# A change to a kernel

A Trainium2 kernel in raw Bass. Each change is traced through the code before it is run; then its result is given, and at the end why.

## The inputs

From the reference program:

~~~python
kernel_name = 'mk_prb_d1_jaxref_r4_a3a1dd'
~~~

The reference program's inputs, by name, type and shape:

~~~text
L0_attn_x: float32 [2, 2048, 256]
L0_attn_Wqk_t: float32 [256, 256]
L0_attn_Wv_t: float32 [256, 256]
L0_attn_Wo_t: float32 [256, 256]
L0_attn_tau_t: float32 [16, 1, 1]
L0_attn_Wqk_c: float32 [256, 256]
L0_attn_Wv_c: float32 [256, 256]
L0_attn_Wo_c: float32 [256, 256]
L0_attn_tau_c: float32 [8, 1, 1]
L0_attn_ln1_w: float32 [256]
L0_attn_ln1_b: float32 [256]
L0_attn_ln2_w: float32 [256]
L0_attn_ln2_b: float32 [256]
L0_attn_gamma1: float32 [256]
L0_attn_gamma2: float32 [256]
L0_ffn_router_W: float32 [256, 8]
L0_ffn_router_b: float32 [8]
L0_ffn_W1: float32 [8, 256, 1024]
L0_ffn_b1: float32 [8, 1024]
L0_ffn_W2: float32 [8, 1024, 256]
L0_ffn_b2: float32 [8, 256]
~~~

## The kernel

This version passes the check below. Parts that the changes do not touch are left out, as marked.

~~~python
from contextlib import ExitStack
import numpy as np
import concourse.bass as bass
from concourse import mybir
F32 = mybir.dt.float32
BF16 = mybir.dt.bfloat16
I32 = mybir.dt.int32
U32 = mybir.dt.uint32
ALU = mybir.AluOpType
# ... lines 10 to 17 stand in the diff
        return
    eng.wait_ge(sem, value)
def apart(eng):
    eng.nop(nofuse=True)
def build(nc, x, Wqk_t, Wv_t, Wo_t, tau_t, Wqk_c, Wv_c, Wo_c, tau_c, ln1_w, ln1_b, ln2_w, ln2_b,
          gamma1, gamma2, router_W, router_b, W1, b1, W2, b2, out):
    NB, S, D = x.shape
    H = tau_t.shape[0]
    CH = tau_c.shape[0]
    DH = D // H
    CD = D // CH
    NE, _, F = W1.shape
    KC = D // P
    FC = F // P
    TOK = NB * S
    TILES = TOK // P
    TB = S // P
    GT = 4
    GROUPS = TILES // GT
    GN = GT * P
    GB = GROUPS // NB
    HC = P // DH
    SLOT_TILES = (TOK - NE) // P + NE
# ... lines 41 to 44 left out
    xt = x.rearrange("b (t p) d -> p (b t) d", p=P)
    outt = out.rearrange("b (t p) d -> p (b t) d", p=P)
# ... lines 47 to 50 left out
    xn_rows = nc.dram_tensor("xn_rows", [P, TILES, D], F32).ap()
    b1_cols = nc.dram_tensor("b1_cols", [NE, P, FC], F32).ap()
    with ExitStack() as ctx:
        def sb(name, shape, dt=F32):
            return ctx.enter_context(nc.sbuf_tensor(name, shape, dt))
        def sem(name):
            return ctx.enter_context(nc.semaphore(name))
        ps = ctx.enter_context(nc.psum_tensor("ps", [P, 8, 512], F32))
        XNW = sb("XNW", [P, 3 * 2 * KC * F])
        XN = XNW[:, 0:TILES * D].rearrange("p (t d) -> p t d", t=TILES)
# ... lines 61 to 65 left out
        YG = Vflat[:, 0:TILES * D].rearrange("p (t d) -> p t d", t=TILES)
        ident = sb("ident", [P, P])
# ... lines 68 to 72 left out
        woc = sb("woc", [P, KC, D])
        wvcT = sb("wvcT", [P, KC, D])
# ... lines 75 to 79 left out
        g2r = sb("g2r", [P, D])
        tau_e = sb("tau_e", [P, NB * H])
        tauc = sb("tauc", [P, KC])
        ones = sb("ones", [P, P])
        blockones = sb("blockones", [P, P])
        diag = sb("diag", [P, CD])
        gate = sb("gate", [P, TILES])
# ... lines 87 to 89 left out
        mv1 = sb("mv1", [P, 2, GT, 2])
        mv2 = sb("mv2", [P, 2, GT, 2])
        st1 = sb("st1", [P, 2, GT, 6])
        ve1 = sb("ve1", [P, 2, GT])
        ve2 = sb("ve2", [P, 2, GT])
        rs1 = sb("rs1", [P, 2, GT])
        rs2 = sb("rs2", [P, 2, GT])
        xg = sb("xg", [P, 2, GT, D])
        work = sb("work", [P, 16640])
        def views(area):
            at = [0]
            def take(shape, dt=F32):
                n = int(np.prod(shape))
                words = n if dt == F32 else n // 2
                v = area[:, at[0]:at[0] + words]
                at[0] += words
                assert at[0] <= area.shape[1], at[0]
                if dt != F32:
                    v = v.bitcast(dt)
                if len(shape) > 1:
                    names = "abcdef"[:len(shape)]
                    v = v.rearrange("p (" + " ".join(names) + ") -> p " + " ".join(names),
                                    **{k: s for k, s in zip(names, shape)})
                return v
            return take
        take = views(Aflat[:, :])
# ... lines 116 to 120 left out
        take = views(work[:, :])
# ... lines 122 to 225 left out
        def fill_v(i, hh):
            nc.gpsimd.tensor_copy(scale[:, hh:hh + 1], tau_e[:, bass.ds(2 * i + hh, 1)]).then_inc(scale_set, 1)
# ... lines 228 to 231 left out
        with nc.Block() as block:
            @block.sync
            def _(sp):
                def load_x(G, par):
                    at_least(sp, xn_ready, G - 1)
                    sp.dma_start(xg[:, par], xt[:, bass.ds(G * GT, GT), :]).then_inc(xload[par], 16)
                def keep(G, par):
                    sp.wait_ge(xn_ready, G + 1)
                    sp.dma_start(XN[:, bass.ds(G * GT, GT), :], xng[:, par]).then_inc(xn_kept[par], 16)
                    sp.dma_start(xn_rows[:, bass.ds(G * GT, GT), :], xng[:, par]).then_inc(xn_kept[par], 16)
# ... lines 242 to 290 left out
            def _(pool):
# ... lines 292 to 323 left out
                def rstd1(G, par):
                    pool.wait_ge(var1_ready, G + 1)
                    nc.gpsimd.tensor_tensor(rs1[:, par], ve1[:, par], nhalf[:, :], ALU.pow).then_inc(rstd1_ready, 1)
# ... lines 327 to 329 left out
                def back(G, par):
                    def step(n):
                        pool.wait_ge(pool_step, 3 + 2 * G + n)
                    rows = slice(0, 64)
                    w = wp[rows, par]
                    pool.wait_ge(w_taken, G + 1)
                    nc.gpsimd.tensor_tensor(wr[rows], wf[rows], w[:, 0], ALU.subtract).then_inc(pool_step, 1)
                    step(1)
                    apart(pool)
                    nc.gpsimd.tensor_copy(w[:, 1], wr[rows]).then_inc(pool_step, 1)
                    step(2)
                    nc.gpsimd.tensor_tensor(w[:, 2], wr[rows], w[:, 1], ALU.subtract).then_inc(w_split, 1)
# ... lines 342 to 354 left out
                pool.wait_ge(v_taken, 2 * GB)
# ... lines 356 to 360 left out
            def _(dve):
                def stats_x(G, par):
                    def step(n):
                        dve.wait_ge(stats1_step, G * 2 + n)
                        apart(dve)
# ... lines 366 to 375 left out
                    nc.vector.tensor_scalar(ve1[:, par], mv1[:, par, :, 1], EPS, None, ALU.add).then_inc(var1_ready, 1)
                def make_xn(G, par):
                    def step(n):
                        dve.wait_ge(stats2_step, G * 2 + n)
                        apart(dve)
# ... lines 381 to 397 left out
                    nc.vector.tensor_scalar(ve2[:, par], mv2[:, par, :, 1], EPS, None, ALU.add).then_inc(var2_ready, 1)
# ... lines 399 to 404 left out
                def back(G, par):
                    dve.wait_ge(q_taken, 2 * G + 2)
                    at_least(dve, q_split, G)
                    nc.vector.tensor_tensor(qr, qf, qp[:, par, 0], ALU.subtract).then_inc(rest_ready, 1)
# ... lines 409 to 411 left out
                    nc.vector.tensor_tensor(qp[:, par, 2], qr, qp[:, par, 1], ALU.subtract).then_inc(q_split, 1)
# ... lines 413 to 427 left out
                nc.vector.tensor_scalar(tau_e[:, :], tau_e[:, :], 2.0 * QK_SCALE, None, ALU.mult).then_inc(scales_made, 1)
# ... lines 429 to 434 left out
                dve.wait_ge(router_done, GROUPS)
                nc.vector.tensor_tensor(lg, ps[:, 2, 0:TILES * NE].rearrange("p (t e) -> p t e", e=NE),
                                        rb.unsqueeze(1).broadcast_to([P, TILES, NE]), ALU.add).then_inc(lg_ready, 1)
                back(GROUPS - 1, 1)
                rows, w = slice(0, 64), wp[0:64, 1]
                dve.wait_ge(w_taken, GROUPS)
                dve.wait_ge(w_split, GROUPS - 1)
                nc.vector.tensor_tensor(wr[rows], wf[rows], w[:, 0], ALU.subtract).then_inc(last_w_step, 1)
                dve.wait_ge(last_w_step, 1)
                nc.vector.tensor_copy(w[:, 1], wr[rows]).then_inc(last_w_step, 1)
                dve.wait_ge(last_w_step, 2)
                nc.vector.tensor_tensor(w[:, 2], wr[rows], w[:, 1], ALU.subtract).then_inc(w_split, 1)
            @block.scalar
            def _(act):
                def group(G, par):
                    for k in range(4):
# ... lines 451 to 455 left out
                        if k < 2:
                            nc.scalar.copy(xnT[:, par, k], ps[:, k]).then_inc(tr_taken, 1)
# ... lines 458 to 461 left out
                    for M in range(KC):
                        act.wait_ge(q_ready, 2 * G + M + 1)
# ... lines 464 to 468 left out
                        nc.scalar.copy(qf[:, M], ps[:, 3 + M]).then_inc(q_taken, 1)
# ... lines 470 to 478 left out
                    nc.scalar.copy(wf[0:64], ps[0:64, 7]).then_inc(w_taken, 1)
# ... lines 480 to 486 left out
                nc.scalar.copy(b1T, ps[:, 0, 0:NE * FC]).then_inc(b1_copied, 1)
                nc.scalar.copy(wvcT[:, :, :], ps[:, 1].rearrange("p (a b) -> p a b", a=KC))
            @block.tensor
            def _(pe):
                def turn(G, par):
                    for k in range(4):
                        src = xng if k < 2 else zg
                        if k == 0:
                            pe.wait_ge(xn_ready, G + 1)
                        if k == 2:
                            pe.wait_ge(z_ready, G + 1)
                        at_least(pe, tr_taken, 4 * G + k - 1)
                        for t in range(GT):
                            last = nc.tensor.transpose(ps[:, k % 2, t * P:(t + 1) * P],
                                                       src[:, par, t, (k % 2) * P:(k % 2 + 1) * P], ident[:, :])
                        last.then_inc(tr_ready, 1)
# ... lines 503 to 541 left out
                pe.wait_ge(tr_taken, 4 * GROUPS)
# ... lines 543 to 558 left out
        PAIRS = NB * H // 2
        STEPS = 2 * TB
        FIRST = PAIRS - SLOT_TILES // 3
        assert SLOT_TILES == 3 * (PAIRS - FIRST)
        SUBS = 10
        TILE_DMAS = 5
        AV, Y, RING = 4, 5, 6
# ... lines 566 to 575 left out
        y_taken = sem("y_taken")
# ... lines 577 to 585 left out
        def plan(i, experts):
            steps = []
            for s in range(STEPS):
# ... lines 589 to 597 left out
                if s == TB + 1:
# ... lines 599 to 603 left out
            for uses in uses_by_step:
                for u in uses:
                    table[u] = k
                    k += 1
            return table
# ... lines 609 to 614 stand in the diff
                def load_stack(i, hh):
                    at_least(sp, logits_ready, 2 * (STEPS * (i - 1) + TB * (hh + 1)))
                    fill_stack(sp, i, hh)
                def load_tile(i, tt):
                    n = 3 * (i - FIRST) + tt
                    at_least(sp, y_taken, n - 2)
                    e = sp.value_load(emap[0:1, bass.ds(n, 1)], min_val=0, max_val=NE - 1)
                    def get(dst, src):
                        sp.dma_start(dst, src).then_inc(tile_loaded[tt], 16)
                    get(xs[:, tt], x_slots[bass.ds(n * P, P), :])
                    get(w1s[:, tt], W1[bass.ds(e, 1)].rearrange("e (c p) f -> p (e c) f", p=P))
                    get(b1s[:, tt], b1_cols[bass.ds(e, 1)].rearrange("e p c -> (e p) c"))
                    get(w2s[:, tt], W2[bass.ds(e, 1)].rearrange("e (c p) n -> p (e c) n", p=P))
                    get(b2s[:, tt], b2[bass.ds(e, 1), :].broadcast_to([P, D]))
                sp.wait_ge(zero_made, 1)
                sp.dma_start(x_slots.rearrange("(k p) d -> p k d", p=P),
                             zero.unsqueeze(1).broadcast_to([P, SLOT_TILES, D])).then_inc(slots_zeroed, 16)
# ... lines 632 to 640 left out
                for par in range(2):
                    sp.wait_ge(parts_stored[par], PART_DMAS * 16 * GROUPS // 2)
# ... lines 643 to 647 left out
                sp.wait_ge(scattered, 16 * TILES)
                for tt in range(3):
                    load_tile(FIRST, tt)
                load_stack(FIRST, 0)
                load_stack(FIRST, 1)
                def ahead(i):
                    load_tile(i + 1, 0)
                    load_stack(i + 1, 0)
                    load_tile(i + 1, 1)
                    load_tile(i + 1, 2)
# ... lines 658 to 663 stand in the diff
                    at_least(pool, av_done, STEPS * (i - 1) + TB * (hh + 1))
                    apart(pool)
                    fill_v(i, hh)
                def store_y(i, tt):
                    n = 3 * (i - FIRST) + tt
                    pool.wait_ge(y_taken, n + 1)
                    pool.dma_start(y_slots[bass.ds(n * P, P), :], ysb[:, tt]).then_inc(y_stored[tt], 16)
                pool.wait_ge(routed, 1)
                pool.wait_ge(slots_zeroed, 16)
                for par in range(2):
                    pool.wait_ge(xn_kept[par], 32 * GROUPS // 2)
                for t in range(TILES):
                    if t == TILES // 2:
                        copy_v(1, 0)
                    nc.gpsimd.indirect_dma_start(x_slots, bass.IndirectOffsetOnAxis(ap=pos_u[:, t:t + 1], axis=0),
                                                 XN[:, t], None).then_inc(scattered, 16)
# ... lines 680 to 691 left out
                for tt in range(3):
                    pool.wait_ge(y_stored[tt], 16 * (PAIRS - FIRST))
            @block.scalar
            def _(act):
                def body(i, route=False):
                    for s in range(STEPS):
                        g = STEPS * i + s
                        if route and s == 2:
                            act.wait_ge(logits_shifted, 1)
                            nc.scalar.activation(ex, lg, ACT.Exp).then_inc(logits_exp, 1)
                        if s % TB == 0:
                            act.wait_ge(scale_set, 2 * i + s // TB + 1)
# ... lines 704 to 715 left out
            def _(dve):
                nc.vector.memset(ps[:, AV], 0.0).then_inc(o_cleared, 1)
                def take_o(i, hh):
                    head = 2 * i + hh
                    dve.wait_ge(av_done, TB * (head + 1))
                    nc.vector.tensor_copy(osb[:, hh], ps[:, AV]).then_inc(o_copied, 1)
                def norm(i, experts, use, hh, shift):
# ... lines 723 to 727 left out
                    nc.vector.reciprocal(r, t4[:, :, :, DH]).then_inc(rec_ready, 1)
# ... lines 729 to 733 left out
                def body(i, experts):
                    uses = plan(i, experts)
                    use = use_numbers(uses)
                    for s in range(STEPS):
# ... lines 738 to 741 left out
                        for u in uses[s]:
# ... lines 743 to 748 left out
                            if kind == "x":
                                nc.vector.tensor_copy(xsT[:, a, b], ps[:, bank(i, k), 0:P]).then_inc(ring_taken, 1)
                            else:
                                nc.vector.tensor_scalar(hT[:, b], ps[:, bank(i, k), 0:P], b1s[:, a, b:b + 1], 0.0,
                                                        ALU.add, ALU.max).then_inc(ring_taken, 1)
                        if experts and s < 3 * SUBS and s % SUBS == SUBS - 1:
                            tt = s // SUBS
                            dve.wait_ge(y_ready, 3 * (i - FIRST) + tt + 1)
                            at_least(dve, y_stored[tt], 16 * (i - FIRST))
                            nc.vector.tensor_tensor(ysb[:, tt], ps[:, Y, 0:D], b2s[:, tt], ALU.add).then_inc(y_taken, 1)
                n = [0]
                def mark(ins):
                    n[0] += 1
                    ins.then_inc(dve_route_step, 1)
                    dve.wait_ge(dve_route_step, n[0])
# ... lines 764 to 770 left out
                nc.vector.tensor_tensor(lg, lg, over_experts(mx), ALU.subtract).then_inc(logits_shifted, 1)
# ... lines 772 to 822 left out
            def _(pe):
# ... lines 824 to 853 left out
                def body(i, experts, last_one=False, route=False):
                    uses = plan(i, experts)
                    use = use_numbers(uses)
                    for s in range(STEPS):
# ... lines 858 to 867 left out
                        sub, tt = s % SUBS, s // SUBS
                        for u in uses[s]:
# ... lines 870 to 874 left out
                            elif kind == "x":
                                if b == 0:
                                    pe.wait_ge(tile_loaded[a], 16 * TILE_DMAS * (i - FIRST + 1))
                                nc.tensor.transpose(ps[:, bank(i, k), 0:P], xs[:, a, b * P:(b + 1) * P],
                                                    ident[:, :]).then_inc(ring_ready, 1)
# ... lines 880 to 886 left out
                        if experts and tt < 3 and sub >= 2:
                            c = sub - 2
                            pe.wait_ge(ring_taken, ring_base(i, experts) + use[("h", tt, c)] + 1)
                            if c == 0:
                                at_least(pe, y_taken, 3 * (i - FIRST) + tt)
                            ins = nc.tensor.matmul(ps[:, Y, 0:D], hT[:, c], w2s[:, tt, c],
                                                   start=(c == 0), stop=(c == FC - 1))
                            if c == FC - 1:
                                ins.then_inc(y_ready, 1)
# ... lines 896 to 899 left out
                with pe.Fori(1, FIRST) as i:
                    body(i, False)
                body(FIRST, True)
                with pe.Fori(FIRST + 1, PAIRS - 1) as i:
                    body(i, True)
                body(PAIRS - 1, True, True)
                at_least(pe, ring_taken, ring_base(PAIRS, True) - 1)
                turn_o(PAIRS, 0, 1, -1)
        take = views(work[:, :])
        At = take([2, GT, D])
        AT = take([2, KC, GN])
# ... lines 911 to 932 stand in the diff
        wo_ready = sem("wo_ready")
        x1_ready = sem("x1_ready")
        c_step = sem("c_step")
# ... lines 936 to 988 stand in the diff
                    b, t0 = G // GB, (G % GB) * GT
                    if not isinstance(G, int) or G >= 2:
                        act.wait_ge(ring3_ready, 4 * G - 8)
                    for t in range(GT):
                        last = nc.scalar.copy(
                            At[:, par, t].rearrange("p (h d) -> p h d", h=H),
                            A[:, bass.ds(b * H, H), bass.ds(t0 + t, 1)].rearrange("p h t d -> p (h t) d"))
                    last.then_inc(at_copied, 1)
                def take_at(G, par):
                    for c in range(KC):
                        act.wait_ge(ring3_ready, use_a(G) + c + 1)
                        if c == 0:
                            at_least(act, wo_ready, 2 * (G - 1))
                        nc.scalar.copy(AT[:, par, c], ps[:, c]).then_inc(ring3_taken, 1)
                def take_a2(G, par):
# ... lines 1004 to 1035 stand in the diff
            @block.vector
# ... lines 1037 to 1043 stand in the diff
                    for k in range(2):
                        dve.wait_ge(wo_ready, 2 * G + k + 1)
                        xv = XN[:, bass.ds(G * GT + 2 * k, 2)]
                        nc.vector.tensor_tensor(xv, ps[:, 2 + k].rearrange("p (t d) -> p t d", t=2), xv,
                                                ALU.add).then_inc(x1_ready, 1)
# ... lines 1049 to 1055 stand in the diff
                        last = nc.vector.bn_aggr(mv1[:, par, t], st1[:, par, t])
# ... lines 1057 to 1145 stand in the diff
            @block.tensor
            def _(pe):
                def attn_out(G, par):
                    pe.wait_ge(at_copied, G + 1)
                    for c in range(KC):
                        at_least(pe, ring3_taken, use_a(G) + c - 1)
                        for t in range(GT):
                            last = nc.tensor.transpose(ps[:, c, t * P:(t + 1) * P], At[:, par, t, c * P:(c + 1) * P],
                                                       ident[:, :])
                        last.then_inc(ring3_ready, 1)
                    pe.wait_ge(ring3_taken, use_a(G) + 2)
                    for k in range(2):
                        at_least(pe, x1_ready, 2 * (G - 1) + k + 1)
                        for t in range(2):
                            for c in range(KC):
                                last = nc.tensor.matmul(ps[:, 2 + k, t * D:(t + 1) * D],
                                                        AT[:, par, c, (2 * k + t) * P:(2 * k + t + 1) * P], wo[:, c],
                                                        start=(c == 0), stop=(c == KC - 1))
                        last.then_inc(wo_ready, 1)
                def gram_of(G, par):
                    b = G // GB
                    pe.wait_ge(a2_ready, G + 1)
                    for c in range(KC):
                        pe.wait_ge(ring3_taken, use_a2(G) + c - 1)
                        for t in range(GT):
# ... lines 1171 to 1227 stand in the diff
                    for k in range(2):
                        at_least(pe, fin_taken, 2 * (G - 2) + k + 1)
                        for t in range(2):
                            for c in range(KC):
                                last = nc.tensor.matmul(ps[:, FIN[par] + k, t * D:(t + 1) * D],
                                                        a2s[:, par, c, (2 * k + t) * P:(2 * k + t + 1) * P],
# ... lines 1234 to 1242 stand in the diff
        "tau_t": "L0_attn_tau_t", "Wqk_c": "L0_attn_Wqk_c", "Wv_c": "L0_attn_Wv_c", "Wo_c": "L0_attn_Wo_c",
        "tau_c": "L0_attn_tau_c", "ln1_w": "L0_attn_ln1_w", "ln1_b": "L0_attn_ln1_b", "ln2_w": "L0_attn_ln2_w",
        "ln2_b": "L0_attn_ln2_b", "gamma1": "L0_attn_gamma1", "gamma2": "L0_attn_gamma2",
        "router_W": "L0_ffn_router_W", "router_b": "L0_ffn_router_b", "W1": "L0_ffn_W1", "b1": "L0_ffn_b1",
        "W2": "L0_ffn_W2", "b2": "L0_ffn_b2"}
# ... lines 1248 to 1262 left out
~~~

## The check

Each version is built for the chip and then run in the instruction-level simulator with its race detector on. The run must end, and the outputs must be finite and agree with the reference within bounds. A version can fail by a data race, a semaphore race, a deadlock, NaN or inf, wrong values, a read of memory that it has not written, or a refusal by the build. The simulator fills memory that was never written with NaN and refuses most reads of bytes that still belong to an earlier tile.

## Change 1, to the kernel above

~~~diff
--- before.py
+++ after.py
@@ -10,8 +10,6 @@
 ACT = mybir.ActivationFunctionType
 AX = mybir.AxisListType
 P = 128
-ALG_P = 10
-FIN = (2, 6)
 EPS = 1e-5
 def at_least(eng, sem, value):
     if isinstance(value, int) and value <= 0:
@@ -609,6 +607,8 @@
         def bank(i, k):
             first = 0 if isinstance(i, int) and i == 0 else 1
             return RING + (first + k) % 2
+        x_again = [sem("x_again0"), sem("x_again1")]
+        xn_back = sem("xn_back")
         with nc.Block() as block:
             @block.sync
             def _(sp):
@@ -658,6 +658,13 @@
                     load_stack(i + 1, 1)
                 with sp.Fori(FIRST, PAIRS - 1) as i:
                     ahead(i)
+                for G in (0, 1):
+                    sp.dma_start(xg[:, G], xt[:, G * GT:(G + 1) * GT, :]).then_inc(x_again[G], 16)
+                for tt, groups in ((0, (0, 1, 6, 7)), (1, (2, 3)), (2, (4, 5))):
+                    sp.wait_ge(y_taken, 3 * (PAIRS - 1 - FIRST) + tt + 1)
+                    for G in groups:
+                        at = slice(G * GT, (G + 1) * GT)
+                        sp.dma_start(XN[:, at], xn_rows[:, at]).then_inc(xn_back, 16)
             @block.gpsimd
             def _(pool):
                 def copy_v(i, hh):
@@ -911,22 +918,23 @@
         a2g = take([2, GT, D])
         a2T = take([KC, TOK])
         a2s = At.rearrange("p g t (c n) -> p g (t c n)", c=KC).rearrange("p g (c n) -> p g c n", c=KC)
-        og = a2g
         take_m = views(XN_REST)
         gram = take_m([NB, KC, D])
         t1 = take_m([NB, KC, D])
         rr = take_m([NB, KC, D])
         mb = take_m([NB, KC, D])
-        pblk = take([NB * KC, P])
-        dd = take([NB * KC, CD])
-        dm = take([NB * KC, CD])
-        ll = take([NB * KC, CD])
-        c4 = take([3, NB * KC])
+        pblk = take([NB, KC, P])
+        dd = take([NB, KC, CD])
+        dm = take([NB, KC, CD])
+        ll = take([NB, KC, CD])
+        c4 = take([NB, 3, KC])
+        T_BANK, D_BANK, R_BANK, M_BANK = (6, 5), (7, 7), (4, 4), (6, 5)
+        FIN = (2, 0)
         def use_a(G):
             return 0 if isinstance(G, int) and G == 0 else 4 * G - 2
         def use_a2(G):
             return 4 * G + 2 if isinstance(G, int) and G == GROUPS - 1 else 4 * G + 4
-        gathered = sem("gathered")
+        gathered = [sem("gathered0"), sem("gathered1")]
         at_copied = sem("at_copied")
         ring3_ready = sem("ring3_ready")
         ring3_taken = sem("ring3_taken")
@@ -936,53 +944,63 @@
         var3_ready = sem("var3_ready")
         rstd3_ready = sem("rstd3_ready")
         a2_ready = sem("a2_ready")
+        expert_added = sem("expert_added")
+        x_added = sem("x_added")
         gram_cleared = sem("gram_cleared")
         gram_done = sem("gram_done")
         gram_copied = sem("gram_copied")
-        alg_pe = sem("alg_pe")
-        alg_dve = sem("alg_dve")
+        corner_turned = sem("corner_turned")
+        t_ready = sem("t_ready")
+        t_copied = sem("t_copied")
+        dots_ready = sem("dots_ready")
+        own_ready = sem("own_ready")
+        norms_ready = sem("norms_ready")
+        alg_step = sem("alg_step")
+        alg_shifted = sem("alg_shifted")
         alg_exp = sem("alg_exp")
+        p_ready = sem("p_ready")
+        r_ready = sem("r_ready")
+        r_copied = sem("r_copied")
+        m_ready = sem("m_ready")
+        mb_ready = sem("mb_ready")
         staged = sem("staged")
         fin_ready = sem("fin_ready")
         fin_taken = sem("fin_taken")
-        sum_ready = sem("sum_ready")
-        x_again = [sem("x_again0"), sem("x_again1")]
-        out_stored = [sem("out_stored0"), sem("out_stored1")]
-        f_step = sem("f_step")
-        xn_back = [sem("xn_back0"), sem("xn_back1")]
+        out_stored = sem("out_stored")
         with nc.Block() as block:
             @block.sync
             def _(sp):
                 def load(G, par):
-                    at_least(sp, sum_ready, G - 1)
+                    sp.wait_ge(x_added, G - 1)
                     sp.dma_start(xg[:, par], xt[:, bass.ds(G * GT, GT), :]).then_inc(x_again[par], 16)
-                def store(G, par):
-                    sp.wait_ge(sum_ready, G + 1)
-                    sp.dma_start(outt[:, bass.ds(G * GT, GT), :], og[:, par]).then_inc(out_stored[par], 16)
-                for b in range(NB):
-                    sp.dma_start(XN[:, b * TB:(b + 1) * TB], xn_rows[:, b * TB:(b + 1) * TB]).then_inc(xn_back[b], 16)
-                load(0, 0)
-                load(1, 1)
-                with sp.Fori(0, GROUPS // 2 - 1) as it:
+                def store(G):
+                    sp.wait_ge(fin_taken, 2 * G + 2)
+                    sp.dma_start(outt[:, bass.ds(G * GT, GT), :], XN[:, bass.ds(G * GT, GT)]).then_inc(out_stored, 16)
+                with sp.Fori(1, GROUPS // 2) as it:
                     for par in range(2):
-                        G = 2 * it + par
-                        store(G, par)
-                        load(G + 2, par)
-                store(GROUPS - 2, 0)
-                store(GROUPS - 1, 1)
-                for par in range(2):
-                    sp.wait_ge(out_stored[par], 16 * GROUPS // 2)
+                        load(2 * it + par, par)
+                with sp.Fori(0, GROUPS) as G:
+                    store(G)
+                sp.wait_ge(out_stored, 16 * GROUPS)
             @block.gpsimd
             def _(pool):
                 def rstd(G, par):
                     pool.wait_ge(var3_ready, G + 1)
                     nc.gpsimd.tensor_tensor(rs1[:, par], ve1[:, par], nhalf[:, :], ALU.pow).then_inc(rstd3_ready, 1)
+                def add_x(G, par):
+                    pool.wait_ge(expert_added, G + 1)
+                    pool.wait_ge(x_again[par], 16 * (G // 2) + 16)
+                    xv = XN[:, G * GT:(G + 1) * GT]
+                    nc.gpsimd.tensor_tensor(xv, xv, xg[:, par], ALU.add).then_inc(x_added, 1)
                 for G in range(GROUPS):
                     rstd(G, G % 2)
                     for t in range(G * GT, (G + 1) * GT):
                         nc.gpsimd.indirect_dma_start(YG[:, t], None, y_slots,
                                                      bass.IndirectOffsetOnAxis(ap=pos_u[:, t:t + 1], axis=0)
-                                                     ).then_inc(gathered, 16)
+                                                     ).then_inc(gathered[G % 2], 16)
+                    if G > 0:
+                        add_x(G - 1, (G - 1) % 2)
+                add_x(GROUPS - 1, 1)
             @block.scalar
             def _(act):
                 def stage_a(G, par):
@@ -1004,32 +1022,48 @@
                     for c in range(KC):
                         act.wait_ge(ring3_ready, use_a2(G) + c + 1)
                         nc.scalar.copy(a2T[:, c, bass.ds(G * GN, GN)], ps[:, c]).then_inc(ring3_taken, 1)
-                stage_a(0, 0)
-                take_at(0, 0)
                 def turn(G, par):
                     stage_a(G + 1, 1 - par)
                     take_at(G + 1, 1 - par)
                     take_a2(G, par)
+                def take_gram(b):
+                    act.wait_ge(gram_done, GB * (b + 1))
+                    bank = ps[:, 4 + b].rearrange("p (c n) -> p c n", c=KC)
+                    nc.scalar.copy(gram[:, b, 0], bank[:, 0]).then_inc(gram_copied, 1)
+                    nc.scalar.copy(gram[:, b, 1, P:D], bank[:, 1, P:D])
+                    act.wait_ge(corner_turned, b + 1)
+                    nc.scalar.copy(gram[:, b, 1, 0:P], bank[:, 1, 0:P]).then_inc(gram_copied, 1)
+                def take_t(b):
+                    act.wait_ge(t_ready, b + 1)
+                    nc.scalar.copy(t1[:, b].rearrange("p c n -> p (c n)"), ps[:, T_BANK[b]]).then_inc(t_copied, 1)
+                def exp_of(b):
+                    act.wait_ge(alg_shifted, b + 1)
+                    nc.scalar.activation(ll[:, b], ll[:, b], ACT.Exp).then_inc(alg_exp, 1)
+                def take_r(b):
+                    act.wait_ge(r_ready, b + 1)
+                    nc.scalar.copy(rr[:, b].rearrange("p c n -> p (c n)"), ps[:, R_BANK[b]]).then_inc(r_copied, 1)
+                def stage_f(G, par):
+                    at_least(act, fin_ready, 2 * (G - 1))
+                    nc.scalar.copy(a2s[:, par], a2T[:, :, bass.ds(G * GN, GN)]).then_inc(staged, 1)
+                stage_a(0, 0)
+                take_at(0, 0)
                 turn(0, 0)
                 turn(1, 1)
                 with act.Fori(1, GROUPS // 2 - 1) as it:
                     for par in range(2):
                         turn(2 * it + par, par)
+                take_gram(0)
+                take_t(0)
                 turn(GROUPS - 2, 0)
                 take_a2(GROUPS - 1, 1)
-                act.wait_ge(gram_done, GROUPS)
-                nc.scalar.copy(gram.rearrange("p b c n -> p b (c n)"), ps[:, 4:6]).then_inc(gram_copied, 1)
-                act.wait_ge(alg_pe, 1)
-                nc.scalar.copy(t1.rearrange("p b c n -> p b (c n)"), ps[:, 6:8]).then_inc(gram_copied, 1)
-                act.wait_ge(alg_exp, 1)
-                nc.scalar.activation(ll, ll, ACT.Exp).then_inc(gram_copied, 1)
-                act.wait_ge(alg_pe, 4)
-                nc.scalar.copy(rr.rearrange("p b c n -> p b (c n)"), ps[:, 6:8]).then_inc(gram_copied, 1)
-                def stage_f(G, par):
-                    at_least(act, fin_ready, 2 * (G - 1))
-                    nc.scalar.copy(a2s[:, par], a2T[:, :, bass.ds(G * GN, GN)]).then_inc(staged, 1)
+                take_gram(1)
+                exp_of(0)
+                take_t(1)
+                take_r(0)
                 stage_f(0, 0)
                 stage_f(1, 1)
+                exp_of(1)
+                take_r(1)
                 with act.Fori(1, GROUPS // 2) as it:
                     for par in range(2):
                         stage_f(2 * it + par, par)
@@ -1037,7 +1071,17 @@
             def _(dve):
                 nc.vector.memset(pblk, 0.0)
                 nc.vector.memset(ps[:, 4:6], 0.0).then_inc(gram_cleared, 1)
-                def normed(G, par):
+                rows = [P, GT, D]
+                def tile(v, G, t):
+                    return v[:, bass.ds(G * GT + t, 1)].rearrange("p a d -> p (a d)")
+                def add_expert(G, par):
+                    dve.wait_ge(gathered[par], 16 * GT * (G // 2) + 16 * GT)
+                    for t in range(GT):
+                        last = nc.vector.scalar_tensor_tensor(tile(XN, G, t), tile(YG, G, t),
+                                                              gate[:, bass.ds(G * GT + t, 1)], tile(XN, G, t),
+                                                              ALU.mult, ALU.add)
+                    last.then_inc(expert_added, 1)
+                def normed(G, par, first=False):
                     def step(n):
                         dve.wait_ge(c_step, 4 * G + n)
                         apart(dve)
@@ -1049,7 +1093,7 @@
                     dve.wait_ge(x1_ready, 2 * G + 2)
                     apart(dve)
                     for t in range(GT):
-                        last = nc.vector.bn_stats(st1[:, par, t], XN[:, bass.ds(G * GT + t, 1)].rearrange("p a d -> p (a d)"))
+                        last = nc.vector.bn_stats(st1[:, par, t], tile(XN, G, t))
                     last.then_inc(c_step, 1)
                     step(1)
                     for t in range(GT):
@@ -1057,89 +1101,89 @@
                     last.then_inc(c_step, 1)
                     step(2)
                     nc.vector.tensor_scalar(ve1[:, par], mv1[:, par, :, 1], EPS, None, ALU.add).then_inc(var3_ready, 1)
+                    if not first:
+                        add_expert(G - 1, 1 - par)
                     dve.wait_ge(rstd3_ready, G + 1)
                     at_least(dve, gram_done, G - 1)
                     for t in range(GT):
-                        last = nc.vector.tensor_scalar(a2g[:, par, t], XN[:, bass.ds(G * GT + t, 1)].rearrange("p a d -> p (a d)"),
-                                                       mv1[:, par, t, 0:1], rs1[:, par, t:t + 1],
-                                                       ALU.subtract, ALU.mult)
+                        last = nc.vector.tensor_scalar(a2g[:, par, t], tile(XN, G, t), mv1[:, par, t, 0:1],
+                                                       rs1[:, par, t:t + 1], ALU.subtract, ALU.mult)
                     last.then_inc(c_step, 1)
                     step(3)
-                    rows = [P, GT, D]
                     nc.vector.tensor_tensor(a2g[:, par], a2g[:, par], l2w[:, :].unsqueeze(1).broadcast_to(rows),
                                             ALU.mult).then_inc(c_step, 1)
                     step(4)
                     nc.vector.tensor_tensor(a2g[:, par], a2g[:, par], l2b[:, :].unsqueeze(1).broadcast_to(rows),
                                             ALU.add).then_inc(a2_ready, 1)
-                for b in range(NB):
-                    dve.wait_ge(xn_back[b], 16)
-                for G in (0, 1):
-                    normed(G, G)
-                with dve.Fori(1, GROUPS // 2) as it:
-                    for par in range(2):
-                        normed(2 * it + par, par)
-                BK = NB * KC
                 n = [0]
                 def mark(ins):
                     n[0] += 1
-                    ins.then_inc(alg_dve, 1)
-                    dve.wait_ge(alg_dve, n[0])
+                    ins.then_inc(alg_step, 1)
+                    dve.wait_ge(alg_step, n[0])
                 def wide(v):
-                    return v.unsqueeze(2).broadcast_to([P, BK, CD])
-                dots = ps[:, 0].rearrange("p (k c) -> p k c", k=BK)
-                dve.wait_ge(alg_pe, 2)
-                for r in range(P // CD):
-                    q = slice(r * CD, (r + 1) * CD)
-                    last = nc.vector.tensor_copy(dd[q], dots[q, :, q])
-                mark(last)
-                mark(nc.vector.tensor_tensor(dm, dd, diag[:, :].unsqueeze(1).broadcast_to([P, BK, CD]), ALU.mult))
-                mark(nc.vector.tensor_reduce(c4[:, 0], dm, AX.X, ALU.add))
-                dve.wait_ge(alg_pe, 3)
-                mark(nc.vector.scalar_tensor_tensor(ll, dd, 2.0, ps[:, 1, 0:BK * CD].rearrange("p (k c) -> p k c", k=BK),
-                                                    ALU.mult, ALU.subtract))
-                mark(nc.vector.tensor_tensor(ll, ll, wide(c4[:, 0]), ALU.subtract))
-                for b in range(NB):
-                    for c in range(KC):
-                        last = nc.vector.tensor_scalar(ll[:, b * KC + c], ll[:, b * KC + c], tauc[:, c:c + 1], None, ALU.mult)
-                mark(last)
-                mark(nc.vector.tensor_reduce(c4[:, 1], ll, AX.X, ALU.max))
-                nc.vector.tensor_tensor(ll, ll, wide(c4[:, 1]), ALU.subtract).then_inc(alg_exp, 1)
-                dve.wait_ge(gram_copied, 3)
-                mark(nc.vector.tensor_reduce(c4[:, 2], ll, AX.X, ALU.add))
-                mark(nc.vector.reciprocal(c4[:, 2], c4[:, 2]))
-                for r in range(P // CD):
-                    q = slice(r * CD, (r + 1) * CD)
-                    last = nc.vector.tensor_tensor(pblk[q, :, q], ll[q], c4[q, 2].unsqueeze(2).broadcast_to([CD, BK, CD]),
-                                                   ALU.mult)
-                mark(last)
-                PB = n[0]
-                assert PB == ALG_P, PB
-                dve.wait_ge(alg_pe, 5)
-                mark(nc.vector.tensor_tensor(mb.rearrange("p b c n -> p (b c) n"),
-                                             ps[:, 2:4].rearrange("p b (c n) -> p (b c) n", c=KC),
-                                             g2r[:, :].unsqueeze(1).broadcast_to([P, BK, D]), ALU.mult))
+                    return v.unsqueeze(2).broadcast_to([P, KC, CD])
+                def own_dots(b):
+                    dots = ps[:, D_BANK[b], 0:KC * P].rearrange("p (k c) -> p k c", k=KC)
+                    dve.wait_ge(dots_ready, b + 1)
+                    for r in range(P // CD):
+                        q = slice(r * CD, (r + 1) * CD)
+                        last = nc.vector.tensor_copy(dd[q, b], dots[q, :, q])
+                    mark(last)
+                    nc.vector.tensor_tensor(dm[:, b], dd[:, b], diag[:, :].unsqueeze(1).broadcast_to([P, KC, CD]),
+                                            ALU.mult).then_inc(own_ready, 1)
+                    dve.wait_ge(own_ready, b + 1)
+                    mark(nc.vector.tensor_reduce(c4[:, b, 0], dm[:, b], AX.X, ALU.add))
+                def shifted_logits(b):
+                    l = ll[:, b]
+                    dve.wait_ge(norms_ready, b + 1)
+                    mark(nc.vector.scalar_tensor_tensor(
+                        l, dd[:, b], 2.0, ps[:, D_BANK[b], KC * P:KC * (P + CD)].rearrange("p (k c) -> p k c", k=KC),
+                        ALU.mult, ALU.subtract))
+                    mark(nc.vector.tensor_tensor(l, l, wide(c4[:, b, 0]), ALU.subtract))
+                    mark(nc.vector.tensor_tensor(l, l, wide(tauc[:, :]), ALU.mult))
+                    mark(nc.vector.tensor_reduce(c4[:, b, 1], l, AX.X, ALU.max))
+                    nc.vector.tensor_tensor(l, l, wide(c4[:, b, 1]), ALU.subtract).then_inc(alg_shifted, 1)
+                def probabilities(b):
+                    l = ll[:, b]
+                    dve.wait_ge(alg_exp, b + 1)
+                    mark(nc.vector.tensor_reduce(c4[:, b, 2], l, AX.X, ALU.add))
+                    mark(nc.vector.reciprocal(c4[:, b, 2], c4[:, b, 2]))
+                    for r in range(P // CD):
+                        q = slice(r * CD, (r + 1) * CD)
+                        last = nc.vector.tensor_tensor(pblk[q, b, :, q], l[q],
+                                                       c4[q, b, 2].unsqueeze(2).broadcast_to([CD, KC, CD]), ALU.mult)
+                    last.then_inc(p_ready, 1)
+                def fold(b):
+                    dve.wait_ge(m_ready, b + 1)
+                    nc.vector.tensor_tensor(mb[:, b], ps[:, M_BANK[b]].rearrange("p (c n) -> p c n", c=KC),
+                                            g2r[:, :].unsqueeze(1).broadcast_to([P, KC, D]), ALU.mult
+                                            ).then_inc(mb_ready, 1)
                 def final(G, par):
-                    def step(k):
-                        dve.wait_ge(f_step, G + k)
-                    at_least(dve, out_stored[par], 16 * (G // 2))
                     for k in range(2):
                         dve.wait_ge(fin_ready, 2 * G + k + 1)
-                        last = nc.vector.tensor_tensor(og[:, par, 2 * k:2 * k + 2],
-                                                       ps[:, FIN[par] + k].rearrange("p (t d) -> p t d", t=2),
-                                                       XN[:, bass.ds(G * GT + 2 * k, 2)], ALU.add)
-                        last.then_inc(fin_taken, 1)
-                    dve.wait_ge(x_again[par], 16 * (G // 2) + 16)
-                    dve.wait_ge(fin_taken, 2 * G + 2)
-                    nc.vector.tensor_tensor(og[:, par], og[:, par], xg[:, par], ALU.add).then_inc(f_step, 1)
-                    step(1)
-                    for t in range(GT):
-                        yv = YG[:, bass.ds(G * GT + t, 1)].rearrange("p a d -> p (a d)")
-                        last = nc.vector.scalar_tensor_tensor(og[:, par, t], yv, gate[:, bass.ds(G * GT + t, 1)],
-                                                              og[:, par, t], ALU.mult, ALU.add)
-                    last.then_inc(sum_ready, 1)
-                dve.wait_ge(gathered, 16 * TILES)
-                for G in (0, 1):
-                    final(G, G)
+                        xv = XN[:, bass.ds(G * GT + 2 * k, 2)]
+                        nc.vector.tensor_tensor(xv, ps[:, FIN[par] + k].rearrange("p (t d) -> p t d", t=2), xv,
+                                                ALU.add).then_inc(fin_taken, 1)
+                dve.wait_ge(xn_back, 16 * GROUPS)
+                normed(0, 0, first=True)
+                normed(1, 1)
+                with dve.Fori(1, GROUPS // 2 - 1) as it:
+                    for par in range(2):
+                        normed(2 * it + par, par)
+                normed(GROUPS - 2, 0)
+                own_dots(0)
+                normed(GROUPS - 1, 1)
+                shifted_logits(0)
+                add_expert(GROUPS - 1, 1)
+                probabilities(0)
+                own_dots(1)
+                fold(0)
+                shifted_logits(1)
+                probabilities(1)
+                dve.wait_ge(x_added, GROUPS)
+                final(0, 0)
+                final(1, 1)
+                fold(1)
                 with dve.Fori(1, GROUPS // 2) as it:
                     for par in range(2):
                         final(2 * it + par, par)
@@ -1171,57 +1215,52 @@
                             last = nc.tensor.transpose(ps[:, c, t * P:(t + 1) * P], a2g[:, par, t, c * P:(c + 1) * P],
                                                        ident[:, :])
                         last.then_inc(ring3_ready, 1)
+                    bank = ps[:, bass.ds(4 + b, 1)]
                     for t in range(GT):
-                        for M in range(KC):
-                            last = nc.tensor.matmul(ps[:, bass.ds(4 + b, 1), M * D:(M + 1) * D].rearrange("p a n -> p (a n)"),
-                                                    a2g[:, par, t, M * P:(M + 1) * P], a2g[:, par, t],
-                                                    start=False, stop=False, skip_group_check=True)
+                        nc.tensor.matmul(bank[:, :, 0:D].rearrange("p a n -> p (a n)"),
+                                         a2g[:, par, t, 0:P], a2g[:, par, t],
+                                         start=False, stop=False, skip_group_check=True)
+                        last = nc.tensor.matmul(bank[:, :, D + P:2 * D].rearrange("p a n -> p (a n)"),
+                                                a2g[:, par, t, P:D], a2g[:, par, t, P:D],
+                                                start=False, stop=False, skip_group_check=True)
                     last.then_inc(gram_done, 1)
-                pe.wait_ge(gram_cleared, 1)
-                attn_out(0, 0)
-                def turn(G, par):
-                    attn_out(G + 1, 1 - par)
-                    gram_of(G, par)
-                turn(0, 0)
-                turn(1, 1)
-                with pe.Fori(1, GROUPS // 2 - 1) as it:
-                    for par in range(2):
-                        turn(2 * it + par, par)
-                turn(GROUPS - 2, 0)
-                gram_of(GROUPS - 1, 1)
-                pe.wait_ge(gram_copied, 1)
-                for b in range(NB):
+                def corner(b):
+                    pe.wait_ge(gram_copied, 2 * b + 1)
+                    nc.tensor.transpose(ps[:, 4 + b, D:D + P], gram[:, b, 0, P:D], ident[:, :]).then_inc(corner_turned, 1)
+                def product_t(b):
+                    pe.wait_ge(gram_copied, 2 * b + 2)
                     for M in range(KC):
                         for c in range(KC):
-                            last = nc.tensor.matmul(ps[:, 6 + b, M * D:(M + 1) * D], gram[:, b, c, M * P:(M + 1) * P],
+                            last = nc.tensor.matmul(ps[:, T_BANK[b], M * D:(M + 1) * D], gram[:, b, c, M * P:(M + 1) * P],
                                                     wqkc[:, c], start=(c == 0), stop=(c == KC - 1))
-                last.then_inc(alg_pe, 1)
-                pe.wait_ge(gram_copied, 2)
-                pe.wait_ge(ring3_taken, 4 * GROUPS)
-                for b in range(NB):
+                    last.then_inc(t_ready, 1)
+                def product_dots(b):
+                    pe.wait_ge(t_copied, b + 1)
+                    at_least(pe, alg_shifted, b)
                     for M in range(KC):
                         for c in range(KC):
-                            last = nc.tensor.matmul(ps[:, 0, (b * KC + M) * P:(b * KC + M + 1) * P],
+                            last = nc.tensor.matmul(ps[:, D_BANK[b], M * P:(M + 1) * P],
                                                     wqkc[:, c, M * P:(M + 1) * P], t1[:, b, c, M * P:(M + 1) * P],
                                                     start=(c == 0), stop=(c == KC - 1))
-                last.then_inc(alg_pe, 1)
-                pe.wait_ge(alg_dve, 2)
-                nc.tensor.matmul(ps[:, 1, 0:NB * KC * CD], blockones[:, :], dm.rearrange("p k c -> p (k c)"),
-                                 start=True, stop=True).then_inc(alg_pe, 1)
-                pe.wait_ge(alg_dve, ALG_P)
-                for b in range(NB):
+                    last.then_inc(dots_ready, 1)
+                def product_norms(b):
+                    pe.wait_ge(own_ready, b + 1)
+                    nc.tensor.matmul(ps[:, D_BANK[b], KC * P:KC * (P + CD)], blockones[:, :],
+                                     dm[:, b].rearrange("p k c -> p (k c)"), start=True, stop=True).then_inc(norms_ready, 1)
+                def product_r(b):
+                    pe.wait_ge(p_ready, b + 1)
+                    at_least(pe, r_copied, b)
                     for c in range(KC):
-                        last = nc.tensor.matmul(ps[:, 6 + b, c * D:(c + 1) * D], pblk[:, b * KC + c], woc[:, c],
+                        last = nc.tensor.matmul(ps[:, R_BANK[b], c * D:(c + 1) * D], pblk[:, b, c], woc[:, c],
                                                 start=True, stop=True)
-                last.then_inc(alg_pe, 1)
-                pe.wait_ge(gram_copied, 4)
-                for b in range(NB):
+                    last.then_inc(r_ready, 1)
+                def product_m(b):
+                    pe.wait_ge(r_copied, b + 1)
                     for k in range(KC):
                         for d in range(KC):
-                            last = nc.tensor.matmul(ps[:, 2 + b, k * D:(k + 1) * D], wvcT[:, d, k * P:(k + 1) * P],
+                            last = nc.tensor.matmul(ps[:, M_BANK[b], k * D:(k + 1) * D], wvcT[:, d, k * P:(k + 1) * P],
                                                     rr[:, b, d], start=(d == 0), stop=(d == KC - 1))
-                last.then_inc(alg_pe, 1)
-                pe.wait_ge(alg_dve, ALG_P + 1)
+                    last.then_inc(m_ready, 1)
                 def finals(G, par):
                     b = G // GB
                     pe.wait_ge(staged, G + 1)
@@ -1234,9 +1273,40 @@
                                                         mb[:, bass.ds(b, 1), c].rearrange("p a n -> p (a n)"),
                                                         start=(c == 0), stop=(c == KC - 1))
                         last.then_inc(fin_ready, 1)
-                for G in (0, 1):
-                    finals(G, G)
-                with pe.Fori(1, GROUPS // 2) as it:
+                def turn(G, par):
+                    attn_out(G + 1, 1 - par)
+                    gram_of(G, par)
+                pe.wait_ge(gram_cleared, 1)
+                attn_out(0, 0)
+                turn(0, 0)
+                turn(1, 1)
+                with pe.Fori(1, GROUPS // 2 - 1) as it:
+                    for par in range(2):
+                        turn(2 * it + par, par)
+                corner(0)
+                product_t(0)
+                attn_out(GROUPS - 1, 1)
+                product_dots(0)
+                gram_of(GROUPS - 2, 0)
+                product_norms(0)
+                gram_of(GROUPS - 1, 1)
+                corner(1)
+                product_t(1)
+                product_r(0)
+                product_dots(1)
+                product_m(0)
+                product_norms(1)
+                pe.wait_ge(ring3_taken, 4 * GROUPS)
+                pe.wait_ge(mb_ready, 1)
+                finals(0, 0)
+                product_r(1)
+                finals(1, 1)
+                product_m(1)
+                with pe.Fori(1, GROUPS // NB // 2) as it:
+                    for par in range(2):
+                        finals(2 * it + par, par)
+                pe.wait_ge(mb_ready, 2)
+                with pe.Fori(GROUPS // NB // 2, GROUPS // 2) as it:
                     for par in range(2):
                         finals(2 * it + par, par)
 _INS = {"x": "L0_attn_x", "Wqk_t": "L0_attn_Wqk_t", "Wv_t": "L0_attn_Wv_t", "Wo_t": "L0_attn_Wo_t",
~~~

### Trace

1. Hunks in order.
   - Module constants `ALG_P` and `FIN` go; `FIN = (2, 0)` becomes local.
   - Second block: `x_again` and `xn_back` are created. SP loads xg for groups 0 and 1, then reloads XN in eight DMAs behind `y_taken`.
   - Views: `og` goes; `pblk`, `dd`, `dm`, `ll`, `c4` are indexed by batch. T, D, R and M banks are (6,5), (7,7), (4,4), (6,5).
   - Semaphores: `gathered` is split by parity, and `alg_pe`/`alg_dve` become named ones.
   - Third block SP: `load` waits on `x_added`, `store` reads XN.
   - Pool: `add_x` adds xg into XN.
   - ACT: `take_gram`, `take_t`, `exp_of`, `take_r` per batch.
   - DVE: `add_expert` inside `normed`; algebra per batch; `final` in place.
   - PE: gram without its lower-left corner, `corner(b)` transposes it; products interleaved; `finals` in two loops.

2. Sizes. The groups 0 to 7 give GROUPS = 8, TILES = 32, GT = 4. With KC = 2, D = 256. SUBS = 10 with `c = sub - 2` gives FC = 8, F = 1024. XNW holds 12288 words and XN the first 8192. The reordered views hold the same word counts as before, so there is no growth in `work`.

3. Does the early XN reload overwrite weights still in use? One group is 1024 words and one tile of w1s is 2048. If w1s comes first, groups 0,1 lie in w1s[0], 2,3 in w1s[1], 4,5 in w1s[2], 6,7 in w2s[0], which matches the printed pairs. The lines placing w1s and w2s are left out. `y_taken` for tile tt of the last pair follows `y_ready`, set by the last matmul reading that tile. The xn_rows stores are ordered too: Pool waits `xn_kept` before the scatter and SP waits `scattered`. DVE waits `xn_back` for 16*8 = 128, all eight DMAs. Whether anything aliases xg in the second block is left out.

4. Residual path. `normed(1)` issues `add_expert(0)` after group 0's a2g read was waited for by `step(3)`. `gathered[0]` must reach 64: four DMAs of 16. The gathers of group 2 follow `rstd(2)`, which needs `var3_ready` 3, set after `add_expert(0)` met its wait; two waves never mix. Group 7 waits 64*3+64 = 256, met by groups 1,3,5,7. `add_x(0)` waits `expert_added` 1 and `x_again[0]` 16; the load of group 2 waits `x_added` 1. `final` waits `x_added` 8. The sum is xn plus attention, gate*y, x, and fin, as before. Store G waits `fin_taken` 2G+2. No gap here.

5. Is there a cycle near the end? PE after its loop (G 2..5): `corner(0)` needs `gram_copied` 1; ACT reaches `take_gram(0)` after `take_a2(5)`, and `gram_done` is at least 4. `corner_turned` releases ACT, then `product_t(0)`, `take_t(0)`. ACT `turn(6)` feeds `attn_out(7)`, whose `x1_ready` 13 and 14 come from `normed(6)`. `product_dots(0)` releases `own_dots(0)`, which precedes `normed(7)`; PE has `gram_of(6)`, `product_norms(0)`, `gram_of(7)`. `normed(7)` needs `gram_done` 6, present. ACT then reaches `take_gram(1)`, `exp_of(0)`, `take_t(1)`, `take_r(0)`. `finals(0)` and `(1)` need `staged` 1 and 2, issued before `exp_of(1)`. `product_r(1)` needs `p_ready` 2, from `probabilities(1)` before DVE waits in `final(0)`. `fold(1)` needs `product_m(1)`, which follows `finals(1)`. No cycle.

6. Values. The gram is symmetric. The transpose of `gram[:, b, 0, P:D]` goes to columns D..D+P, which is row block 1, columns 0:P, read by `bank[:, 1, 0:P]`. The transpose may clear has_written bits of bank 4+b, but `gram_done` 4(b+1) says accumulation there is over. `wide(tauc[:, :])` multiplies column c as the old loop did. Norms take columns 256 to 256+2*CD in bank 7, inside one bank for CD up to 128.

7. PSUM reuse.
   - Bank 7: `product_norms` waits `own_ready`, after the dots copy is marked complete; `product_dots(1)` waits `alg_shifted` 1. Ordered.
   - Bank 6: `product_m(0)` waits `r_copied` 1, later on ACT than `take_t(0)`. Ordered.
   - Bank 5: `product_t(1)` waits `gram_copied` 4, `product_m(1)` waits `r_copied` 2. Ordered.
   - Bank 4: `product_r(0)` comes after `gram_copied` 2; `product_r(1)` waits `r_copied` 1. Ordered.
   - FIN banks 0 and 1 follow `ring3_taken` 32, and banks 2 and 3 follow `mb_ready` 1, after DVE's `normed(7)`. Ordered.

8. The corner itself. ACT issues `nc.scalar.copy(gram[:, b, 0], bank[:, 0]).then_inc(gram_copied, 1)` and then, without increment or wait, `nc.scalar.copy(gram[:, b, 1, P:D], bank[:, 1, P:D])`. PE does `pe.wait_ge(gram_copied, 2 * b + 1)` and writes `ps[:, 4 + b, D:D + P]`. For b = 0 the wait is for 1, which the first copy supplies. The second copy then reads bank 4, columns 384 to 511, while PE may write bank 4, columns 256 to 383. Does anything order the two? `corner_turned` is waited on only after the second copy is issued, and holds back only the third. `gram_copied` 2 comes after the transpose. Nothing orders them.

9. Do disjoint columns excuse it? The Trainium skill's PSUM page says a TensorE write and a ScalarE read in one bank and quadrant collide even at disjoint columns, raise `PSUM_COLLISION`, and mostly give the reader wrong data. Both accesses span all 128 partitions. The timing makes it likely as well: the 128-column copy starts as soon as the 256-column one ends, just when the semaphore frees PE. For b = 1 the pattern repeats in bank 5 with `gram_copied` 3. Elsewhere the code keeps separate engines in separate banks, such as the two RING banks for 128-column tiles.

10. Weighing. Data flow, counts and wait order hold, and no bytes overlap without an order. The one open pair is the second gram copy against the corner transpose, in bank 4 and again in bank 5. If the detector judges PSUM by bank, this is reported first, as a data race. If it compares only bytes, the version would pass, and the riskiest new access would be the in-place `final`, closed by `dve.wait_ge(x_added, GROUPS)`. The forecast is the bank conflict.

Verdict before the run: it fails with a data race (chance of passing: 36 in 100).

### Result

The version failed with a data race.

~~~text
PsumBankConflict: PSUM bank conflict (core 0): PE WRITE(ps) and the earlier Activation READ(ps) both use PSUM bank 4, partitions 0-31, and nothing orders them: the earlier instruction is Activation instruction #1195 and engine PE is only synchronized with Activation instructions through #1194.
Prior Instruction I-6333 : ACT TensorCopy out=[dt.float32@XNW_set+8576:[[12288, 128], [1, 128]]] in=[dt.float32@ps_set+2432:[[4096, 128], [1, 128]]] 
Current Instruction I-7217 :  PE Matmult wait:S[gram_copied]>=1 out=[dt.float32@ps_set+2304:[[4096, 128], [1, 128]]] in=[dt.float32@ident_set:[[128, 128], [1, 128]], dt.float32@XNW_set+8320:[[12288, 128], [1, 128]]] start_tensor_calc=True stop_tensor_calc=True is_transpose=True tile_size=(128, 128) tile_position=(0, 0)  update:S[corner_turned]++1
~~~

## Trying a fix

Step 8 found this, in bank 4. The PE transpose writing `ps` from word 2304 waits only `gram_copied` >= 1, supplied by ACT #1194; the read from word 2432 is #1195, the uncounted second copy. The repair makes that increment cover both copies, for both values of `b`.

~~~diff
--- before.py
+++ after.py
@@ -1030,6 +1030,6 @@
                     act.wait_ge(gram_done, GB * (b + 1))
                     bank = ps[:, 4 + b].rearrange("p (c n) -> p c n", c=KC)
-                    nc.scalar.copy(gram[:, b, 0], bank[:, 0]).then_inc(gram_copied, 1)
-                    nc.scalar.copy(gram[:, b, 1, P:D], bank[:, 1, P:D])
+                    nc.scalar.copy(gram[:, b, 0], bank[:, 0])
+                    nc.scalar.copy(gram[:, b, 1, P:D], bank[:, 1, P:D]).then_inc(gram_copied, 1)
                     act.wait_ge(corner_turned, b + 1)
                     nc.scalar.copy(gram[:, b, 1, 0:P], bank[:, 1, 0:P]).then_inc(gram_copied, 1)
~~~

The first increment of each batch now follows both early reads, so `corner(b)` waits for the first gram row and releases the bank only after ACT has left it. Counts stay at two per batch and the third copy still waits `corner_turned`, so no wait cycle arises. The other printed bank handovers recount as ordered. A pass is likely; the remaining risk is a second fault in the early XN and xg loads, whose aliases rest on left-out lines. Chance of passing: 77 in 100.

The patched version passed the check.

The pass bears the cause out: the increment of `gram_copied` now follows both early reads, and the detector accepts it as covering the first copy too. The patched version was not run on a chip. The patch cures the fault and keeps the whole change. It gives up only the chance for the transpose to start between the two copies; the third copy was already held by `corner_turned`. The forecast's remaining risk, aliases on left-out lines, did not show.

## Why change 1 failed

The rule that decides the case stands in the message and on the Trainium skill's PSUM page: two engines must not use one bank and quadrant unordered. The earlier kernel's third block computed all gram blocks by matmul and copied banks 4 and 5 together, with no transpose into either bank there.

A chip would be exposed too: the page records `PSUM_COLLISION` and mostly wrong data for the reader when such accesses overlap, even at disjoint columns. Overlap here is likely, not run.

The trace in hindsight. Step 8 decided it, and step 9 supplied the bank rule. The failing run settles step 10's doubt: between two engines the detector judges PSUM by bank and quadrant, not by bytes. The repeat in bank 5 follows from the code, while the message names only bank 4; the one patched line pair serves both batches. Step 3 assumed the w1s and w2s layout from left-out lines; the patched version's pass agrees with it. Step 9's timing argument remains an estimate, not run.

To carry over. When one engine's PSUM read is split into several instructions and another engine then reads or writes the same bank and quadrant, check that the order between the two covers the last of those reads, for instance by an awaited increment on that read or on a later compute instruction of its engine, even where the columns are disjoint.
